# A change to a kernel

A Trainium2 kernel in raw Bass. Each change is traced through the code before it is run; then its result is given, and at the end why.

## The inputs

From the reference program:

~~~python
kernel_name = 'mk_prb_d1_jaxref_r8_ec2a3d'
~~~

The reference program's inputs, by name, type and shape:

~~~text
L0_attn_x: float32 [32, 256, 128]
L0_attn_w_down_q: float32 [64, 128]
L0_attn_w_down_kv: float32 [64, 128]
L0_attn_w_up_q: float32 [1024, 64]
L0_attn_w_up_k: float32 [1024, 64]
L0_attn_w_up_v: float32 [1024, 64]
L0_attn_w_out: float32 [128, 1024]
L0_attn_ln_scale: float32 [128]
L0_attn_ln_bias: float32 [128]
L0_ffn_W_fc: float32 [512, 128]
L0_ffn_W_proj: float32 [128, 512]
~~~

## The kernel

This version passes the check below. Parts that the changes do not touch are left out, as marked.

~~~python
from contextlib import ExitStack
import numpy as np
import concourse.bass as bass
from concourse import mybir
F32 = mybir.dt.float32
F32R = mybir.dt.float32r
ALU = mybir.AluOpType
ACT = mybir.ActivationFunctionType
AXIS_X = mybir.AxisListType.X
B, S, D = 32, 256, 128
H, DH, L = 16, 64, 64
F = 512
P = 128
TT = S // P
PAIRS = H // 2
STEPS = B * PAIRS
UNROLL = 2
BODY = UNROLL * PAIRS
# ... lines 19 to 28 stand in the diff
    return isinstance(n, int) and not 0 <= n < end
def spike_levels():
    f = np.float32
    def count(y):
# ... lines 33 to 38 left out
    levels = []
# ... lines 40 to 46 left out
def build(nc, x, wup, wdown, wkv_t, wv, wo_t, ln_cols, wfc_t, wproj_t, rope, ident, sel, out):
    ctx = ExitStack()
    with ctx:
        def sb(name, shape, dt=F32):
            return ctx.enter_context(nc.sbuf_tensor(name, shape, dt))
        def pb(name, shape):
# ... lines 53 to 70 stand in the diff
        xn_sb = sb("xn_sb", [P, 2, TT, D])
        z_sb = sb("z_sb", [P, TT, D])
        stats = sb("stats", [P, TT, 6])
# ... lines 74 to 77 left out
        shift = sb("shift", [P, 2, TT])
        h_t = sb("h_t", [P, S])
        xn_t = sb("xn_t", [P, S])
# ... lines 81 to 110 stand in the diff
        w_first, w_later = sem("w_first"), sem("w_later")
        x_loaded = [sem(f"x_loaded{i}") for i in range(2)]
        stored = [sem(f"stored{i}") for i in range(2)]
# ... lines 114 to 134 stand in the diff
        eps_ready, rstd_ready, shift_ready = sem("eps_ready"), sem("rstd_ready"), sem("shift_ready")
        xn_ready, z_ready = sem("xn_ready"), sem("z_ready")
        tr_ready, tr_evac = sem("tr_ready"), sem("tr_evac")
        cc_ready = sem("cc_ready")
# ... lines 139 to 156 stand in the diff
                eng.sem_inc(s, HEAD)
        first_loads = [
            (ln_sb[:, :], ln_cols), (ident_sb[:, :], ident), (wdown_sb[:, :], wdown),
            (wup_raw[0:L, :, :], wup), (wup_raw[L:P, :, :], wup), (wkv_sb[:, :], wkv_t),
# ... lines 161 to 168 stand in the diff
        out_v = out.rearrange("b (t p) d -> b p t d", p=P)
        block = ctx.enter_context(nc.Block())
        def run(eng, prologue, step):
# ... lines 172 to 184 left out
        def _(sp):
            def load_x(n, par):
                sp.dma_start(x_sb[:, par, :, :], x_v[n]).then_inc(x_loaded[par], 16)
# ... lines 188 to 199 stand in the diff
                    sp.dma_start(dst, src).then_inc(w_first, 16)
                load_x(1, 1)
                for dst, src in later_loads:
# ... lines 203 to 220 stand in the diff
        def _(pe):
# ... lines 222 to 228 stand in the diff
                    nc.tensor.matmul(bank, wup_hi[:, which, cols], rhs, start=True, stop=False)
                    last = nc.tensor.matmul(bank, wup_lo[:, which, cols], rhs, start=False, stop=True)
# ... lines 231 to 282 stand in the diff
                last.then_inc(ckv_mm, 1)
            def ffn_in(n, half):
                if isinstance(n, int) and n == 0:
                    pe.wait_ge(w_later, LATER_LOADED)
                if half == 0:
                    pe.wait_ge(ckv_ready, done(n))
                else:
                    pe.wait_ge(relu_done, done(2 * n))
                for j in range(2):
                    c = 2 * half + j
                    last = nc.tensor.matmul(ps_a[:, j * S:(j + 1) * S], wfc_sb[:, c * P:(c + 1) * P], xn_t[:, :],
                                            start=True, stop=True)
# ... lines 295 to 318 stand in the diff
                if c == 0:
                    pe.wait_ge(acc_ready, done(b - 1))
                else:
                    pe.wait_ge(u_norm, done(CHUNKS * b + c - 1))
                for j in range(2):
                    last = nc.tensor.matmul(ps_b[:, j * S:(j + 1) * S], sel_sb[:, 2 * c + j, :], rden_t[:, :],
                                            start=True, stop=True)
                last.then_inc(bc_ready, 1)
            def attention_out(b, c):
                if c == 0:
                    pe.wait_ge(u_norm, done(CHUNKS * b + CHUNKS - 1))
                for pair in (2 * c, 2 * c + 1):
                    last = nc.tensor.matmul(ps_b[:, 0:S], wvo_sb[:, pair, :], u_n[:, pair, :],
                                            start=(pair == 0), stop=(pair == PAIRS - 1))
                last.then_inc(out_part, 1)
            def transpose_sum(b):
# ... lines 335 to 342 stand in the diff
                    last = nc.tensor.transpose(ps_a[:, t * D:(t + 1) * D], acc_t[:, t * P:(t + 1) * P], ident_sb[:, :])
                last.then_inc(fin_ready, 1)
            def value_by_output():
                pe.wait_ge(w_later, LATER_LOADED)
                for half in range(2):
                    for j in range(PAIRS // 2):
# ... lines 349 to 392 stand in the diff
                transpose_inputs(0, 0)
                latents(0)
            def step(i, s):
                g, b0, p = i * BODY + s, s // PAIRS, s % PAIRS
# ... lines 397 to 436 stand in the diff
                    act.wait_ge(res_ready, done(n - 2))
                    act.wait_ge(tr_ready, done(n - 2))
                    dst, ready = xn_sb[:, par, :, :], xn_ready
                else:
                    act.wait_ge(tr_ready, done(n - 1))
                    dst, ready = z_sb[:, :, :], z_ready
                for t in range(TT):
                    last = nc.scalar.activation(dst[:, t, :], x_sb[:, par, t, :], ACT.Identity,
                                                bias=shift[:, which, t:t + 1], scale=rstd[:, which, t:t + 1])
                last.then_inc(ready, 1)
            def copy_inputs(n):
# ... lines 448 to 450 left out
                nc.scalar.copy(xn_t[:, :], ps_a[:, S:2 * S]).then_inc(tr_evac, 1)
            def copy_latents(n, par):
                act.wait_ge(ckv_mm, done(n))
                nc.scalar.copy(ckv[:, par, :, :], ps_a[:, 0:TT * L].rearrange("p (t l) -> p t l", t=TT))\
                    .then_inc(ckv_ready, 1)
            def relu(n, half):
# ... lines 457 to 472 stand in the diff
                    normalise(0, 0, which)
                copy_inputs(0)
            def step(i, s):
# ... lines 476 to 507 stand in the diff
        @block.vector
# ... lines 509 to 529 stand in the diff
                dve.wait_ge(rt_ready, done(b - 1))
                high = rden_hl[:, :, 0:H]
                nc.vector.tensor_copy(high, rden[:, :, :]).then_inc(rden_hi, 1)
                dve.wait_ge(rden_hi, done(b))
                nc.vector.tensor_tensor(rden_hl[:, :, H:2 * H], rden[:, :, :], high.bitcast(F32), ALU.subtract)\
                    .then_inc(rden_split, 1)
            def normalise_u(b, c):
                dve.wait_ge(bc_ready, done(CHUNKS * b + c))
                dve.wait_ge(u_evac, done(PAIRS * b + 2 * c + 1))
                if not outside(b - 1, B):
                    dve.wait_ge(out_part, done(CHUNKS * (b - 1) + c))
                nc.vector.tensor_tensor(u_n[:, 2 * c:2 * c + 2, :], u_raw[:, 2 * c:2 * c + 2, :],
                                        ps_b[:, :].rearrange("p (j s) -> p j s", j=2), ALU.mult).then_inc(u_norm, 1)
            def moments_of(n, par, i):
                dve.wait_ge(x_loaded[par], 16 * (i + 1))
                for t in range(TT):
                    last = nc.vector.bn_stats(stats[:, t, :], x_sb[:, par, t, :])
                last.then_inc(stats_ready, 1)
                dve.wait_ge(stats_ready, done(n))
                dve.wait_ge(shift_ready, done(n - 1))
                dve.sem_inc(dve_waited, 1)
                for t in range(TT):
                    last = nc.vector.bn_aggr(moments[:, t, :], stats[:, t, :])
                last.then_inc(moments_ready, 1)
            def split_latents(n, par):
                dve.wait_ge(cc_ready, done(n))
                for which in range(2):
                    rows = slice(which * L, (which + 1) * L)
                    last = nc.vector.tensor_copy(latent[rows, par, which, :], ps_a[rows, 0:S])
                last.then_inc(latent_hi, 1)
                dve.wait_ge(latent_hi, done(n))
                for which in range(2):
                    rows, other = slice(which * L, (which + 1) * L), slice((1 - which) * L, (2 - which) * L)
                    last = nc.vector.tensor_tensor(latent[other, par, which, :], ps_a[rows, 0:S],
                                                   latent[rows, par, which, :].bitcast(F32), ALU.subtract)
# ... lines 565 to 576 stand in the diff
                dve.wait_ge(out_part, done(CHUNKS * b + CHUNKS - 1))
                dve.wait_ge(lif, done(b * LIF_OPS + LIF_OPS - 1))
                dve.wait_ge(fin_ready, done(b - 1))
                nc.vector.scalar_tensor_tensor(acc_t[:, :], count[:, par, :], 1.0 / NUM_STEPS, ps_b[:, 0:S],
                                               ALU.mult, ALU.add).then_inc(acc_ready, 1)
            def finish(b, par, i):
                dve.wait_ge(fin_ready, done(b))
                dve.wait_ge(res_ready, done(b))
                dve.wait_ge(stored[par], 16 * (i + 1))
                nc.vector.tensor_tensor(out_sb[:, par, :, :].rearrange("p t d -> p (t d)"), ps_a[:, 0:TT * D],
                                        resid[:, par, :], ALU.add).then_inc(final_done, 1)
            def prologue():
                start_counters(dve, "dve")
                for par in range(2):
# ... lines 591 to 644 stand in the diff
                pool.sem_inc(pool_waited, 1)
                nc.gpsimd.tensor_scalar(var_eps[:, 0, :], moments[:, :, 1], LN_EPS, None, ALU.add)
                nc.gpsimd.tensor_scalar(var_eps[:, 1, :], moments[:, :, 1], 1.0 + LN_EPS, LN_EPS * LN_EPS,
                                        ALU.mult, ALU.add)
                nc.gpsimd.tensor_scalar(neg_mean[:, :], moments[:, :, 0], -1.0, None, ALU.mult).then_inc(eps_ready, 1)
# ... lines 650 to 657 left out
            def residual(b, par):
                pool.wait_ge(final_done, done(b - 2))
                pool.wait_ge(xn_ready, done(b))
                nc.gpsimd.tensor_tensor(resid[:, par, :], x_sb[:, par, :, :].rearrange("p t d -> p (t d)"),
                                        xn_sb[:, par, :, :].rearrange("p t d -> p (t d)"), ALU.add)\
                    .then_inc(res_ready, 1)
# ... lines 664 to 670 stand in the diff
                nc.gpsimd.memset(minus_half[:, :, :], -0.5).then_inc(setup_pool, 1)
                pool.wait_ge(setup_pool, 1)
                inverse_std(0)
# ... lines 674 to 687 stand in the diff
    inv_freq = 1.0 / base ** (np.arange(0, DH, 2, dtype=np.float32) / DH)
    freqs = np.outer(np.arange(S, dtype=np.float32), inv_freq)
    cos = np.concatenate([np.cos(freqs), np.cos(freqs)], -1)[:, ::2]
# ... lines 691 to 699 stand in the diff
        for h in range(2):
            for part in range(2):
                sel[part * H + 2 * pair + h, pair, h * L:(h + 1) * L] = 1.0
    return sel
def kernel(**inputs):
# ... lines 705 to 723 left out
    ins, args = {}, []
    for name, v in arrays.items():
        v = np.ascontiguousarray(v)
        ins[f"in_{name}"] = v
        args.append(nc.dram_tensor(f"in_{name}", v.shape, mybir.dt.from_np(v.dtype), kind="ExternalInput").ap())
    args.append(nc.dram_tensor("out", (B, S, D), F32, kind="ExternalOutput").ap())
# ... lines 730 to 732 left out
~~~

## The check

Each version is built for the chip and then run in the instruction-level simulator with its race detector on. The run must end, and the outputs must be finite and agree with the reference within bounds. A version can fail by a data race, a semaphore race, a deadlock, NaN or inf, wrong values, a read of memory that it has not written, or a refusal by the build. The simulator fills memory that was never written with NaN and refuses most reads of bytes that still belong to an earlier tile.

## Change 1, to the kernel above

~~~diff
--- before.py
+++ after.py
@@ -19,10 +19,12 @@
 FC = F // P
 LN_EPS = 1e-5
 BETA, THRESHOLD, NUM_STEPS = 0.9, 1.0, 5
-LEAD = {"project": 4, "add": 3, "scores": 2, "transpose": 1, "multiply": 0}
-FIRST = -6
+LEAD = {"project": 11, "rope": 9, "scores": 7, "turn": 6, "multiply": 0}
+FIRST = -LEAD["project"]
 CHUNKS = PAIRS // 2
-HEAD = 4
+GROUP = 4
+Q = P // 32
+HEAD = 8
 def done(n):
     return n + 1 + HEAD
 def outside(n, end):
@@ -53,18 +55,23 @@
             return ctx.enter_context(nc.psum_tensor(name, shape, F32))
         def sem(name):
             return ctx.enter_context(nc.semaphore(name))
-        wup_raw = sb("wup_raw", [P, 2, H * DH])
+        turned = sb("turned", [P, 2, Q, GROUP, S])
+        gathered = sb("gathered", [P, 2, Q, GROUP, 2, 2, TT, 32])
+        spare = [turned[:, c, :, :, :].rearrange("p q g s -> p (q g s)") for c in range(2)]
+        wup_raw = spare[0][:, 0:2 * H * DH].rearrange("p (w c) -> p w c", w=2)
+        sel_raw = spare[1][:, 0:PAIRS * P].rearrange("p (j c) -> p j c", j=PAIRS)
+        wv_sb = spare[1][:, 1024:1024 + PAIRS * L].rearrange("p (j c) -> p j c", j=PAIRS)
+        wo_sb = spare[1][:, 2048:2048 + PAIRS * D].rearrange("p (j c) -> p j c", j=PAIRS)
         wup_hi = sb("wup_hi", [P, 2, H * DH], F32R)
         wup_lo = sb("wup_lo", [P, 2, H * DH], F32R)
         wdown_sb = sb("wdown_sb", [P, 2 * L])
         wkv_sb = sb("wkv_sb", [P, L])
-        wv_sb = sb("wv_sb", [P, PAIRS, L])
-        wo_sb = sb("wo_sb", [P, PAIRS, D])
         wvo_sb = sb("wvo_sb", [P, PAIRS, D])
         ln_sb = sb("ln_sb", [P, 2])
         wfc_sb = sb("wfc_sb", [P, F])
         wproj_sb = sb("wproj_sb", [P, FC, D])
         rope_sb = sb("rope_sb", [P, 2, 2, S])
+        cos_sb, sin_sb = rope_sb[:, 0, :, :], rope_sb[:, 1, :, :]
         ident_sb = sb("ident_sb", [P, P])
         minus_half = sb("minus_half", [P, 2, TT])
         x_sb = sb("x_sb", [P, 2, TT, D])
@@ -81,30 +88,25 @@
         latent = sb("latent", [P, 2, 2, S], F32R)
         ckv = sb("ckv", [P, 2, TT, L])
         relu_sb = sb("relu_sb", [P, FC, S])
-        hidden = sb("hidden", [P, FC, S])
-        drive = sb("drive", [P, 2, S])
         count = sb("count", [P, 2, S])
         acc_t = sb("acc_t", [P, S])
         resid = sb("resid", [P, 2, TT * D])
         out_sb = sb("out_sb", [P, 2, TT, D])
-        cos_sin = sb("cos_sin", [P, 2, 2, 2, S])
-        sin_sw = sb("sin_sw", [P, 2, 2, S])
-        qk = sb("qk", [P, 2, 2, S])
+        raw = sb("raw", [P, 2, 2, 2, S])
+        partner = sb("partner", [P, 2, 2, 2, S])
+        qk = sb("qk", [P, 4, 2, S])
         neg_max = sb("neg_max", [P, 2, 2, TT])
         den = sb("den", [P, 2, TT, H])
         rden = sb("rden", [P, TT, H])
         rden_hl = sb("rden_hl", [P, TT, P], F32R)
         rden_t = sb("rden_t", [P, S], F32R)
-        sel_raw = sb("sel_raw", [P, PAIRS, P])
         sel_sb = sb("sel_sb", [P, PAIRS, P], F32R)
-        prob = sb("prob", [P, 2, 2, TT, S])
-        prob_t = sb("prob_t", [P, 2, 2, TT, S])
+        prob = sb("prob", [P, 2, Q, 2, 2, TT, 32])
         u_raw = sb("u_raw", [P, PAIRS, S])
         u_n = sb("u_n", [P, PAIRS, S])
         ps_qk = pb("ps_qk", [P, 2, S])
-        ps_s = [pb(f"ps_s{h}", [P, TT, S]) for h in range(2)]
-        ps_t = [pb(f"ps_t{h}", [P, TT, S]) for h in range(2)]
-        ps_u = pb("ps_u", [P, 512])
+        ps_s = pb("ps_s", [P, 2, 2, TT, S])
+        ps_u = pb("ps_u", [P, 2, S])
         ps_a = pb("ps_a", [P, 512])
         ps_b = pb("ps_b", [P, 512])
         levels = spike_levels()
@@ -114,21 +116,19 @@
         setup_dve = sem("setup_dve")
         setup_pool = sem("setup_pool")
         setup_pe = sem("setup_pe")
-        dve_waited, pool_waited = sem("dve_waited"), sem("pool_waited")
+        dve_waited, pool_waited, sp_waited = sem("dve_waited"), sem("pool_waited"), sem("sp_waited")
         up_ready = sem("up_ready")
-        rot_ready = sem("rot_ready")
+        cos_ready, raw_ready, sin_ready = sem("cos_ready"), sem("raw_ready"), sem("sin_ready")
         swapped = [sem(f"swapped{i}") for i in range(2)]
         rope_done = sem("rope_done")
-        s_ready = [sem(f"s_ready{h}") for h in range(2)]
-        max_ready = [sem(f"max_ready{h}") for h in range(2)]
-        exp_done = [sem(f"exp_done{h}") for h in range(2)]
+        s_ready, max_ready, exp_done = sem("s_ready"), sem("max_ready"), sem("exp_done")
         rden_ready, rden_hi, rden_split = sem("rden_ready"), sem("rden_hi"), sem("rden_split")
         rt_ready, rt_evac = sem("rt_ready"), sem("rt_evac")
         bc_ready, u_norm = sem("bc_ready"), sem("u_norm")
         out_part = sem("out_part")
         acc_ready, fin_ready = sem("acc_ready"), sem("fin_ready")
-        t_ready = [sem(f"t_ready{h}") for h in range(2)]
-        pt_ready = [sem(f"pt_ready{h}") for h in range(2)]
+        turn_done = sem("turn_done")
+        moved = [sem(f"moved{i}") for i in range(2)]
         u_ready = sem("u_ready")
         u_evac = sem("u_evac")
         stats_ready, moments_ready = sem("stats_ready"), sem("moments_ready")
@@ -139,18 +139,19 @@
         latent_hi, latent_split = sem("latent_hi"), sem("latent_split")
         ckv_mm, ckv_ready = sem("ckv_mm"), sem("ckv_ready")
         fc_ready, relu_done, sq_done = sem("fc_ready"), sem("relu_done"), sem("sq_done")
-        y_ready, drive_ready = sem("y_ready"), sem("drive_ready")
+        y_ready = sem("y_ready")
         res_ready = sem("res_ready")
         lif = sem("lif")
         final_done = sem("final_done")
         LIF_OPS = NUM_STEPS
         by_engine = {
-            "pe": [up_ready, *s_ready, *t_ready, u_ready, tr_ready, cc_ready, ckv_mm, fc_ready, y_ready,
+            "pe": [up_ready, s_ready, u_ready, tr_ready, cc_ready, ckv_mm, fc_ready, y_ready,
                    rt_ready, bc_ready, out_part, fin_ready],
-            "dve": [rot_ready, *max_ready, rden_ready, rden_hi, rden_split, stats_ready, moments_ready, latent_hi, latent_split, lif, u_norm, acc_ready, final_done],
-            "act": [u_evac, *exp_done, *pt_ready, tr_evac, ckv_ready, relu_done, drive_ready, rt_evac,
+            "dve": [cos_ready, max_ready, turn_done, rden_ready, rden_hi, rden_split, stats_ready, moments_ready,
+                    latent_hi, latent_split, lif, u_norm, acc_ready, final_done],
+            "act": [u_evac, raw_ready, exp_done, tr_evac, ckv_ready, relu_done, rt_evac,
                     xn_ready, z_ready],
-            "pool": [rope_done, eps_ready, rstd_ready, shift_ready, sq_done, res_ready],
+            "pool": [sin_ready, rope_done, eps_ready, rstd_ready, shift_ready, sq_done, res_ready],
         }
         def start_counters(eng, who):
             for s in by_engine[who]:
@@ -161,8 +162,8 @@
             (rope_sb[:, :, :, :], rope),
         ]
         later_loads = [
-            (wfc_sb[:, :], wfc_t), (wproj_sb[:, :, :], wproj_t), (wv_sb[:, :, :], wv), (wo_sb[:, :, :], wo_t),
-            (sel_raw[:, :, :], sel),
+            (wfc_sb[:, :], wfc_t), (wproj_sb[:, :, :], wproj_t), (wv_sb, wv), (wo_sb, wo_t),
+            (sel_raw, sel),
         ]
         FIRST_LOADED, LATER_LOADED = 16 * len(first_loads), 16 * len(later_loads)
         x_v = x.rearrange("b (t p) d -> b p t d", p=P)
@@ -188,12 +189,24 @@
             def store(b, par):
                 sp.wait_ge(final_done, done(b))
                 sp.dma_start(out_v[b], out_sb[:, par, :, :]).then_inc(stored[par], 16)
-            def exchange(g, s):
-                par = s % 2
-                sp.wait_ge(rot_ready, done(g))
+            def exchange(g, s, i):
+                duo = s // 2
+                sp.wait_ge(raw_ready, done(g))
+                sp.sem_inc(sp_waited, 1)
+                sp.wait_ge(rope_done, done(g - 4))
                 for odd in range(2):
-                    sp.dma_start(sin_sw[1 - odd::2, par, :, :], cos_sin[odd::2, par, 1, :, :])\
-                        .then_inc(swapped[par], 16)
+                    sp.dma_start(partner[1 - odd::2, duo % 2, :, :, :], raw[odd::2, duo % 2, :, :, :])\
+                        .then_inc(swapped[duo % 2], 16)
+            def move(g, s, half):
+                par = (s // GROUP) % 2
+                if half == 0:
+                    sp.wait_ge(turn_done, done(g))
+                    sp.sem_inc(sp_waited, 1)
+                    sp.wait_ge(u_ready, done(g - 2 * GROUP))
+                for rows in (2 * half, 2 * half + 1):
+                    for block_of in range(Q):
+                        sp.dma_start(gathered[32 * block_of:32 * block_of + 32, par, rows, :, :, :, :, :],
+                                     turned[32 * rows:32 * rows + 32, par, block_of, :, :]).then_inc(moved[par], 16)
             def prologue():
                 load_x(0, 0)
                 for dst, src in first_loads:
@@ -203,18 +216,19 @@
                     sp.dma_start(dst, src).then_inc(w_later, 16)
             def step(i, s):
                 g, b0, p = i * BODY + s, s // PAIRS, s % PAIRS
-                b, ahead = i * UNROLL + b0, LEAD["project"]
-                if not outside(g + ahead, STEPS):
-                    exchange(g + ahead, s + ahead)
-                if p == 1 and not outside(b, B):
-                    if not outside(b + 2, B):
-                        sp.wait_ge(res_ready, done(b))
-                        load_x(b + 2, b0)
-                    if not outside(b - 2, B):
-                        store(b - 2, b0)
+                b, ahead, turn = i * UNROLL + b0, LEAD["project"], LEAD["turn"]
+                if p == 0 and not outside(b, B) and not outside(b + 2, B):
+                    sp.wait_ge(res_ready, done(b))
+                    load_x(b + 2, b0)
+                if (s + ahead) % 2 == 1 and not outside(g + ahead, STEPS):
+                    exchange(g + ahead, s + ahead, i)
+                if (s + turn) % GROUP == GROUP - 1 and not outside(g + turn, STEPS):
+                    move(g + turn, s + turn, 0)
+                if (s + turn) % GROUP == 0 and not outside(g + turn - 1, STEPS):
+                    move(g + turn - 1, s + turn - 1, 1)
+                if p == 6 and not outside(b - 1, B):
+                    store(b - 1, 1 - b0)
             run(sp, prologue, step)
-            store(B - 2, (B - 2) % 2)
-            store(B - 1, (B - 1) % 2)
             for par in range(2):
                 sp.wait_ge(stored[par], 16 * (B // 2) + 16)
         @block.tensor
@@ -222,7 +236,7 @@
             def project(g, s, i):
                 if s % PAIRS == 0:
                     pe.wait_ge(latent_split, done(i * UNROLL + s // PAIRS))
-                pe.wait_ge(rot_ready, done(g - 1))
+                pe.wait_ge(raw_ready, done(g - 1))
                 cols = slice((s % PAIRS) * P, (s % PAIRS + 1) * P)
                 for which in range(2):
                     bank, rhs = ps_qk[:, which, :], latent[:, (s // PAIRS) % 2, which, :]
@@ -231,52 +245,44 @@
                 last.then_inc(up_ready, 1)
             def scores(g, s):
                 pe.wait_ge(rope_done, done(g))
-                for h in range(2):
-                    pe.wait_ge(exp_done[h], done(g - 1))
-                par = s % 2
+                pe.wait_ge(exp_done, done(g - 2))
                 for t in range(TT):
                     for h in range(2):
                         rows = slice(h * DH, (h + 1) * DH)
-                        mm = nc.tensor.matmul(ps_s[h][:, t, :], qk[rows, par, 0, t * P:(t + 1) * P],
-                                              qk[rows, par, 1, :], start=True, stop=True)
-                        if t == TT - 1:
-                            mm.then_inc(s_ready[h], 1)
-            def transpose_probs(g, s, h):
-                pe.wait_ge(exp_done[h], done(g))
-                pe.wait_ge(pt_ready[h], done(g - 1))
-                for kt in range(TT):
-                    for t in range(TT):
-                        last = nc.tensor.transpose(ps_t[h][:, kt, t * P:(t + 1) * P],
-                                                   prob[:, s % 2, h, t, kt * P:(kt + 1) * P], ident_sb[:, :])
-                last.then_inc(t_ready[h], 1)
+                        last = nc.tensor.matmul(ps_s[:, s % 2, h, t, :], qk[rows, s % 4, 0, t * P:(t + 1) * P],
+                                                qk[rows, s % 4, 1, :], start=True, stop=True)
+                last.then_inc(s_ready, 1)
             def weigh_latents(g, s, i):
                 if isinstance(g, int) and g == 0:
                     pe.wait_ge(setup_dve, 4)
-                for h in range(2):
-                    pe.wait_ge(pt_ready[h], done(g))
+                if s % GROUP == 0:
+                    pe.wait_ge(moved[(s // GROUP) % 2], (i * (BODY // GROUP // 2) + s // GROUP // 2 + 1) * 16 * Q * Q)
                 pe.wait_ge(u_evac, done(g - 1))
+                if s % PAIRS == 4:
+                    pe.wait_ge(rt_evac, done(i * UNROLL + s // PAIRS))
                 if s % PAIRS == 0:
                     pe.wait_ge(ckv_ready, done(i * UNROLL + s // PAIRS))
                 for kt in range(TT):
                     for h in range(2):
-                        last = nc.tensor.matmul(ps_u[h * L:(h + 1) * L, 0:S], ckv[:, (s // PAIRS) % 2, kt, :],
-                                                prob_t[:, s % 2, h, kt, :], start=(kt == 0), stop=(kt == TT - 1))
+                        last = nc.tensor.matmul(
+                            ps_u[h * L:(h + 1) * L, 0, :], ckv[:, (s // PAIRS) % 2, kt, :],
+                            gathered[:, (s // GROUP) % 2, :, s % GROUP, h, kt, :, :].rearrange("p i t r -> p t i r"),
+                            start=(kt == 0), stop=(kt == TT - 1))
                 last.then_inc(u_ready, 1)
             def transpose_inputs(n, par):
                 pe.wait_ge(xn_ready, done(n))
                 pe.wait_ge(z_ready, done(n))
-                pe.wait_ge(drive_ready, done(n - 1))
+                pe.wait_ge(relu_done, done(2 * (n - 1) + 1))
                 for src, at in ((z_sb[:, :, :], 0), (xn_sb[:, par, :, :], S)):
                     for t in range(TT):
                         last = nc.tensor.transpose(ps_a[:, at + t * P:at + (t + 1) * P], src[:, t, :], ident_sb[:, :])
                 last.then_inc(tr_ready, 1)
             def latents(n):
                 pe.wait_ge(tr_evac, done(n))
-                pe.wait_ge(rt_evac, done(n - 2))
                 nc.tensor.matmul(ps_a[:, 0:S], wdown_sb[:, :], h_t[:, :], start=True, stop=True).then_inc(cc_ready, 1)
             def latents_by_token(n):
                 pe.wait_ge(latent_split, done(n))
-                pe.wait_ge(final_done, done(n - 3))
+                pe.wait_ge(lif, done((n - 1) * LIF_OPS + LIF_OPS - 1))
                 for t in range(TT):
                     last = nc.tensor.matmul(ps_a[:, t * L:(t + 1) * L], h_t[:, t * P:(t + 1) * P], wkv_sb[:, :],
                                             start=True, stop=True)
@@ -295,24 +301,21 @@
                 last.then_inc(fc_ready, 1)
             def ffn_out(n, half):
                 if half == 0:
-                    pe.wait_ge(relu_done, done(2 * n + 1))
+                    pe.wait_ge(final_done, done(n - 2))
+                    if not outside(n + 1, B):
+                        pe.wait_ge(latent_split, done(n + 1))
                 pe.wait_ge(sq_done, done(2 * n + half))
                 for j in range(2):
                     c = 2 * half + j
-                    last = nc.tensor.matmul(ps_a[:, 0:S], wproj_sb[:, c, :], hidden[:, c, :],
+                    last = nc.tensor.matmul(ps_a[:, 0:S], wproj_sb[:, c, :], relu_sb[:, c, :],
                                             start=(c == 0), stop=(c == FC - 1))
                 if half == 1:
                     last.then_inc(y_ready, 1)
             def transpose_rden(b):
                 pe.wait_ge(rden_split, done(b))
-                if not outside(b + 2, B):
-                    pe.wait_ge(tr_evac, done(b + 2))
-                elif not outside(b + 1, B):
-                    pe.wait_ge(drive_ready, done(b + 1))
-                else:
-                    pe.wait_ge(final_done, done(b - 2))
+                pe.wait_ge(u_evac, done(PAIRS * b + 3))
                 for t in range(TT):
-                    last = nc.tensor.transpose(ps_a[:, t * P:(t + 1) * P], rden_hl[:, t, :].bitcast(F32), ident_sb[:, :])
+                    last = nc.tensor.transpose(ps_u[:, 1, t * P:(t + 1) * P], rden_hl[:, t, :].bitcast(F32), ident_sb[:, :])
                 last.then_inc(rt_ready, 1)
             def broadcast_rden(b, c):
                 pe.wait_ge(rt_evac, done(b))
@@ -335,8 +338,8 @@
                 pe.wait_ge(acc_ready, done(b))
                 if not outside(b + 3, B):
                     pe.wait_ge(latent_split, done(b + 3))
-                elif not outside(b + 1, B):
-                    pe.wait_ge(rt_evac, done(b + 1))
+                elif not outside(b + 2, B):
+                    pe.wait_ge(relu_done, done(2 * (b + 2) + 1))
                 else:
                     pe.wait_ge(final_done, done(b - 1))
                 for t in range(TT):
@@ -349,44 +352,35 @@
                         pair = half * PAIRS // 2 + j
                         for h in range(2):
                             rows = slice(h * DH, (h + 1) * DH)
-                            last = nc.tensor.matmul((ps_u, ps_b)[half][h * L:(h + 1) * L, j * D:(j + 1) * D],
+                            last = nc.tensor.matmul((ps_u[:, :, :].rearrange("p j s -> p (j s)"), ps_b)[half][h * L:(h + 1) * L, j * D:(j + 1) * D],
                                                     wv_sb[rows, pair, :], wo_sb[rows, pair, :],
                                                     start=True, stop=True)
                 last.then_inc(setup_pe, 1)
             def extras(b, b0, p):
                 n = b + 1
                 if not outside(n, B):
-                    if isinstance(b, int) and b == -1:
-                        if p == 2:
-                            latents_by_token(n)
-                            ffn_in(n, 0)
-                        elif p == 3:
-                            ffn_in(n, 1)
-                            value_by_output()
-                        elif p == 4:
-                            ffn_out(n, 0)
-                            ffn_out(n, 1)
-                    elif p == 0:
+                    if p == 0:
                         latents_by_token(n)
                     elif p in (1, 2):
                         ffn_in(n, p - 1)
-                    elif p in (3, 4):
-                        ffn_out(n, p - 3)
+                    elif p == 6:
+                        ffn_out(n, 1)
                 if not outside(b + 2, B):
-                    if p == 5:
+                    if p == 3:
                         transpose_inputs(b + 2, b0)
-                    elif p == 6:
+                    elif p == 4:
                         latents(b + 2)
                 if not outside(b - 1, B):
-                    if p < 3:
-                        broadcast_rden(b - 1, p + 1)
-                    elif p < 7:
-                        attention_out(b - 1, p - 3)
-                if p == 7:
-                    if not outside(b, B):
-                        broadcast_rden(b, 0)
-                    if not outside(b - 1, B):
+                    if p == 0:
+                        broadcast_rden(b - 1, 3)
+                    elif p < 5:
+                        attention_out(b - 1, p - 1)
+                    elif p == 5:
                         transpose_sum(b - 1)
+                if p >= 5 and not outside(b, B):
+                    broadcast_rden(b, p - 5)
+                if p == 3 and isinstance(b, int) and b == -1:
+                    value_by_output()
             def prologue():
                 start_counters(pe, "pe")
                 pe.wait_ge(w_first, FIRST_LOADED)
@@ -397,40 +391,44 @@
                 b = i * UNROLL + b0
                 if not outside(g + LEAD["scores"], STEPS):
                     scores(g + LEAD["scores"], s + LEAD["scores"])
-                if p == 6 and not outside(b, B):
+                if p == 4 and not outside(b, B):
                     transpose_rden(b)
-                if not outside(g + LEAD["transpose"], STEPS):
-                    for h in range(2):
-                        transpose_probs(g + LEAD["transpose"], s + LEAD["transpose"], h)
+                extras(b, b0, p)
                 if not outside(g + LEAD["project"], STEPS):
                     project(g + LEAD["project"], s + LEAD["project"], i)
-                extras(b, b0, p)
+                if p == 5 and not outside(b + 1, B):
+                    ffn_out(b + 1, 0)
                 if not outside(g, STEPS):
                     weigh_latents(g, s, i)
             run(pe, prologue, step)
         @block.scalar
         def _(act):
-            def exponentials(g, s, h, i):
-                act.wait_ge(max_ready[h], done(g))
-                act.wait_ge(t_ready[h], done(g - 2))
+            def exponentials(g, s, i):
+                act.wait_ge(max_ready, done(g))
+                act.wait_ge(turn_done, done(g - 2))
                 bpar, pair = (s // PAIRS) % 2, s % PAIRS
-                if pair == 0 and h == 0:
+                if pair == 0:
                     act.wait_ge(rden_ready, done(i * UNROLL + s // PAIRS - 2))
-                for t in range(TT):
-                    last = nc.scalar.activation(prob[:, s % 2, h, t, :], ps_s[h][:, t, :], ACT.Exp,
-                                                bias=neg_max[:, s % 2, h, t:t + 1],
-                                                accum_out=den[:, bpar, t, 2 * pair + h:2 * pair + h + 1])
-                last.then_inc(exp_done[h], 1)
-            def copy_transposed(g, s, h):
-                act.wait_ge(t_ready[h], done(g))
-                act.wait_ge(u_ready, done(g - 2))
-                nc.scalar.copy(prob_t[:, s % 2, h, :, :], ps_t[h][:, :, :]).then_inc(pt_ready[h], 1)
+                for h in range(2):
+                    for t in range(TT):
+                        last = nc.scalar.activation(
+                            prob[:, s % 2, :, h, :, t, :].rearrange("p j k c -> p k j c"),
+                            ps_s[:, s % 2, h, t, :].rearrange("p (k j c) -> p k j c", k=2, j=Q), ACT.Exp,
+                            bias=neg_max[:, s % 2, h, t:t + 1],
+                            accum_out=den[:, bpar, t, 2 * pair + h:2 * pair + h + 1])
+                last.then_inc(exp_done, 1)
+            def copy_projected(g, s, i):
+                duo = s // 2
+                act.wait_ge(cos_ready, done(g))
+                if s % 2 == 0 and not outside(g - 4, STEPS):
+                    act.wait_ge(swapped[duo % 2], (i * (BODY // 4) + duo // 2) * 32)
+                nc.scalar.copy(raw[:, duo % 2, s % 2, :, :], ps_qk[:, :, :]).then_inc(raw_ready, 1)
             def copy_u(g, s, i):
                 act.wait_ge(u_ready, done(g))
                 b, pair = i * UNROLL + s // PAIRS, s % PAIRS
                 if pair % 2 == 0 and not outside(b - 1, B):
                     act.wait_ge(u_norm, done(CHUNKS * (b - 1) + pair // 2))
-                nc.scalar.copy(u_raw[:, pair, :], ps_u[:, 0:S]).then_inc(u_evac, 1)
+                nc.scalar.copy(u_raw[:, pair, :], ps_u[:, 0, :]).then_inc(u_evac, 1)
             def normalise(n, par, which):
                 act.wait_ge(shift_ready, done(n))
                 if which == 0:
@@ -457,16 +455,11 @@
                 act.wait_ge(fc_ready, done(2 * n + half))
                 nc.scalar.activation(relu_sb[:, 2 * half:2 * half + 2, :],
                                      ps_a[:, :].rearrange("p (c s) -> p c s", c=2), ACT.Relu).then_inc(relu_done, 1)
-            def copy_y(n, par):
-                act.wait_ge(y_ready, done(n))
-                if not outside(n - 2, B):
-                    act.wait_ge(lif, done((n - 2) * LIF_OPS + LIF_OPS - 1))
-                nc.scalar.copy(drive[:, par, :], ps_a[:, 0:S]).then_inc(drive_ready, 1)
             def copy_rden(b):
                 act.wait_ge(rt_ready, done(b))
                 if not outside(b - 1, B):
                     act.wait_ge(bc_ready, done(CHUNKS * (b - 1) + CHUNKS - 1))
-                nc.scalar.copy(rden_t[:, :], ps_a[:, 0:S]).then_inc(rt_evac, 1)
+                nc.scalar.copy(rden_t[:, :], ps_u[:, 1, :]).then_inc(rt_evac, 1)
             def prologue():
                 start_counters(act, "act")
                 for which in range(2):
@@ -476,32 +469,23 @@
                 g, b0, p = i * BODY + s, s // PAIRS, s % PAIRS
                 b = i * UNROLL + b0
                 n, par = b + 1, (b0 + 1) % 2
-                if p == 6 and not outside(b, B):
+                if p == 4 and not outside(b, B):
                     copy_rden(b)
                 if not outside(g + LEAD["scores"], STEPS):
-                    for h in range(2):
-                        exponentials(g + LEAD["scores"], s + LEAD["scores"], h, i)
-                if not outside(g + LEAD["transpose"], STEPS):
-                    for h in range(2):
-                        copy_transposed(g + LEAD["transpose"], s + LEAD["transpose"], h)
+                    exponentials(g + LEAD["scores"], s + LEAD["scores"], i)
                 if not outside(n, B):
-                    if isinstance(n, int) and n == 0:
-                        if p == 2:
-                            copy_latents(n, par)
-                            relu(n, 0)
-                        elif p == 3:
-                            relu(n, 1)
-                    elif p == 0:
+                    if p == 0:
                         copy_latents(n, par)
                     elif p in (1, 2):
                         relu(n, p - 1)
-                    if p == 4:
-                        copy_y(n, par)
                 if not outside(b + 2, B):
-                    if p in (3, 4):
-                        normalise(b + 2, b0, p - 3)
-                    elif p == 5:
+                    if p == 2:
+                        normalise(b + 2, b0, 0)
+                        normalise(b + 2, b0, 1)
+                    elif p == 3:
                         copy_inputs(b + 2)
+                if not outside(g + LEAD["project"], STEPS):
+                    copy_projected(g + LEAD["project"], s + LEAD["project"], i)
                 if not outside(g, STEPS):
                     copy_u(g, s, i)
             run(act, prologue, step)
@@ -509,21 +493,24 @@
         def _(dve):
             def rotate(g, s):
                 dve.wait_ge(up_ready, done(g))
-                dve.wait_ge(rope_done, done(g - 2))
-                for which in range(2):
-                    last = nc.vector.tensor_tensor(
-                        cos_sin[:, s % 2, :, which, :],
-                        ps_qk[:, which, :].unsqueeze(1).to_broadcast([P, 2, S]),
-                        rope_sb[:, which, :, :], ALU.mult)
-                last.then_inc(rot_ready, 1)
-            def row_max(g, s, h):
-                dve.wait_ge(s_ready[h], done(g))
-                dve.wait_ge(exp_done[h], done(g - 2))
-                nc.vector.tensor_reduce(neg_max[:, s % 2, h, :], ps_s[h][:, :, :], AXIS_X, ALU.max,
-                                        negate=True).then_inc(max_ready[h], 1)
+                dve.wait_ge(s_ready, done(g - 4))
+                nc.vector.tensor_tensor(qk[:, s % 4, :, :], ps_qk[:, :, :], cos_sb, ALU.mult).then_inc(cos_ready, 1)
+            def row_max(g, s):
+                dve.wait_ge(s_ready, done(g))
+                dve.wait_ge(exp_done, done(g - 2))
+                nc.vector.tensor_reduce(neg_max[:, s % 2, :, :], ps_s[:, s % 2, :, :, :], AXIS_X, ALU.max,
+                                        negate=True).then_inc(max_ready, 1)
+            def turn(g, s, i):
+                par = (s // GROUP) % 2
+                dve.wait_ge(exp_done, done(g))
+                if s % GROUP == 0 and not outside(g - 2 * GROUP, STEPS):
+                    dve.wait_ge(moved[par], (i * (BODY // GROUP // 2) + s // GROUP // 2) * 16 * Q * Q)
+                    dve.sem_inc(dve_waited, 1)
+                nc.vector.transpose(turned[:, par, :, s % GROUP, :],
+                                    prob[:, s % 2, :, :, :, :, :].rearrange("p j h k t c -> p j (h k t c)"))\
+                    .then_inc(turn_done, 1)
             def invert_sums(b, b0):
-                for h in range(2):
-                    dve.wait_ge(exp_done[h], done(PAIRS * b + PAIRS - 1))
+                dve.wait_ge(exp_done, done(PAIRS * b + PAIRS - 1))
                 dve.wait_ge(rden_split, done(b - 1))
                 nc.vector.reciprocal(rden[:, :, :], den[:, b0, :, :]).then_inc(rden_ready, 1)
                 dve.wait_ge(rden_ready, done(b))
@@ -565,12 +552,12 @@
                 last.then_inc(latent_split, 1)
             def integrate(b, par, k):
                 if k == 0:
-                    dve.wait_ge(drive_ready, done(b))
+                    dve.wait_ge(y_ready, done(b))
                     dve.wait_ge(acc_ready, done(b - 2))
-                    ins = nc.vector.tensor_scalar(count[:, par, :], drive[:, par, :], levels[0], None, ALU.is_gt)
+                    ins = nc.vector.tensor_scalar(count[:, par, :], ps_a[:, 0:S], levels[0], None, ALU.is_gt)
                 else:
                     dve.wait_ge(lif, done(b * LIF_OPS + k - 1))
-                    ins = nc.vector.scalar_tensor_tensor(count[:, par, :], drive[:, par, :], levels[k],
+                    ins = nc.vector.scalar_tensor_tensor(count[:, par, :], ps_a[:, 0:S], levels[k],
                                                          count[:, par, :], ALU.is_gt, ALU.add)
                 ins.then_inc(lif, 1)
             def add_spikes(b, par):
@@ -591,54 +578,59 @@
                     dve.sem_inc(stored[par], 16)
                 moments_of(0, 0, 0)
                 dve.wait_ge(w_first, FIRST_LOADED)
-                nc.vector.tensor_copy(wup_hi[:, :, :], wup_raw[:, :, :]).then_inc(setup_dve, 1)
+                nc.vector.tensor_copy(wup_hi[:, :, :], wup_raw).then_inc(setup_dve, 1)
                 dve.wait_ge(setup_dve, 1)
-                nc.vector.tensor_tensor(wup_lo[:, :, :], wup_raw[:, :, :], wup_hi[:, :, :].bitcast(F32),
+                nc.vector.tensor_tensor(wup_lo[:, :, :], wup_raw, wup_hi[:, :, :].bitcast(F32),
                                         ALU.subtract).then_inc(setup_dve, 1)
                 split_latents(0, 0)
                 nc.vector.memset(rden_hl[:, :, :].bitcast(F32), 0.0)
             def copy_value_by_output():
                 dve.wait_ge(setup_pe, 1)
-                nc.vector.tensor_copy(sel_sb[:, :, :], sel_raw[:, :, :]).then_inc(setup_dve, 1)
-                nc.vector.tensor_copy(wvo_sb[:, 0:PAIRS // 2, :], ps_u[:, :].rearrange("p (j d) -> p j d", d=D))
+                nc.vector.tensor_copy(sel_sb[:, :, :], sel_raw).then_inc(setup_dve, 1)
+                nc.vector.tensor_copy(wvo_sb[:, 0:PAIRS // 2, :], ps_u[:, :, :].rearrange("p j s -> p (j s)").rearrange("p (j d) -> p j d", d=D))
                 nc.vector.tensor_copy(wvo_sb[:, PAIRS // 2:PAIRS, :],
                                       ps_b[:, :].rearrange("p (j d) -> p j d", d=D)).then_inc(setup_dve, 1)
             def step(i, s):
                 g, b0, p = i * BODY + s, s // PAIRS, s % PAIRS
                 b = i * UNROLL + b0
-                if p == 6 and not outside(b, B):
+                if p == 5 and not outside(b - 1, B):
+                    add_spikes(b - 1, 1 - b0)
+                if not outside(g + LEAD["scores"], STEPS):
+                    row_max(g + LEAD["scores"], s + LEAD["scores"])
+                if p == 1 and not outside(b, B):
                     invert_sums(b, b0)
-                if not outside(g + LEAD["scores"], STEPS):
-                    for h in range(2):
-                        row_max(g + LEAD["scores"], s + LEAD["scores"], h)
-                if p == 7 and not outside(b - 1, B):
-                    add_spikes(b - 1, 1 - b0)
-                if not outside(b, B):
-                    if p < LIF_OPS:
-                        integrate(b, b0, p)
+                if p == 5 and not outside(b - 1, B):
+                    finish(b - 1, 1 - b0, i - 1 + b0)
+                if not outside(g + LEAD["turn"], STEPS):
+                    turn(g + LEAD["turn"], s + LEAD["turn"], i)
+                if not outside(g + LEAD["project"], STEPS):
+                    rotate(g + LEAD["project"], s + LEAD["project"])
+                if p == 0:
+                    if not outside(b - 1, B):
+                        normalise_u(b - 1, 3)
+                    if not outside(b + 2, B):
+                        moments_of(b + 2, b0, i + 1)
                 elif p == 3 and isinstance(b, int) and b == -1:
                     copy_value_by_output()
-                if p == 2 and not outside(b + 2, B):
-                    moments_of(b + 2, b0, i + 1)
-                if not outside(g + LEAD["project"], STEPS):
-                    rotate(g + LEAD["project"], s + LEAD["project"])
-                if p < 3 and not outside(b - 1, B):
-                    normalise_u(b - 1, p + 1)
-                if p == 6 and not outside(b + 2, B):
+                elif p == 4 and not outside(b + 2, B):
                     split_latents(b + 2, b0)
-                if p == 7:
+                elif p >= 5:
                     if not outside(b, B):
-                        normalise_u(b, 0)
-                    if not outside(b - 1, B):
-                        finish(b - 1, 1 - b0, i - 1 + b0)
+                        normalise_u(b, p - 5)
+                    if p >= 6 and not outside(b + 1, B):
+                        for k in ((0, 1), (2, 3, 4))[p - 6]:
+                            integrate(b + 1, 1 - b0, k)
             run(dve, prologue, step)
         @block.gpsimd
         def _(pool):
             def add_rotated(g, s, i):
-                pool.wait_ge(swapped[s % 2], (i * (BODY // 2) + s // 2 + 1) * 32)
-                pool.wait_ge(s_ready[1], done(g - 2))
-                nc.gpsimd.tensor_tensor(qk[:, s % 2, :, :], cos_sin[:, s % 2, 0, :, :], sin_sw[:, s % 2, :, :],
-                                        ALU.add).then_inc(rope_done, 1)
+                duo = s // 2
+                pool.wait_ge(swapped[duo % 2], (i * (BODY // 4) + duo // 2 + 1) * 32)
+                other = partner[:, duo % 2, s % 2, :, :]
+                nc.gpsimd.tensor_tensor(other, other, sin_sb, ALU.mult).then_inc(sin_ready, 1)
+                pool.wait_ge(sin_ready, done(g))
+                pool.wait_ge(cos_ready, done(g))
+                nc.gpsimd.tensor_tensor(qk[:, s % 4, :, :], qk[:, s % 4, :, :], other, ALU.add).then_inc(rope_done, 1)
             def inverse_std(n):
                 pool.wait_ge(moments_ready, done(n))
                 pool.wait_ge(shift_ready, done(n - 1))
@@ -664,7 +656,7 @@
             def square(n, half):
                 pool.wait_ge(relu_done, done(2 * n + half))
                 c = slice(2 * half, 2 * half + 2)
-                nc.gpsimd.tensor_tensor(hidden[:, c, :], relu_sb[:, c, :], relu_sb[:, c, :], ALU.mult)\
+                nc.gpsimd.tensor_tensor(relu_sb[:, c, :], relu_sb[:, c, :], relu_sb[:, c, :], ALU.mult)\
                     .then_inc(sq_done, 1)
             def prologue():
                 start_counters(pool, "pool")
@@ -674,14 +666,14 @@
             def step(i, s):
                 g, b0, p = i * BODY + s, s // PAIRS, s % PAIRS
                 b = i * UNROLL + b0
-                if p == 3 and not outside(b + 2, B):
+                if p == 1 and not outside(b + 2, B):
                     inverse_std(b + 2)
-                if not outside(g + LEAD["add"], STEPS):
-                    add_rotated(g + LEAD["add"], s + LEAD["add"], i)
-                if p == 0 and not outside(b, B):
-                    residual(b, b0)
-                if not outside(b + 1, B) and p in (2, 3):
+                if not outside(g + LEAD["rope"], STEPS):
+                    add_rotated(g + LEAD["rope"], s + LEAD["rope"], i)
+                if p in (2, 3) and not outside(b + 1, B):
                     square(b + 1, p - 2)
+                if p == 6 and not outside(b + 1, B):
+                    residual(b + 1, 1 - b0)
             run(pool, prologue, step)
 def rope_tables():
     base = 10000.0
@@ -691,9 +683,9 @@
     sin = np.concatenate([np.sin(freqs), np.sin(freqs)], -1)[:, ::2]
     d = np.arange(P) % DH
     sign = np.where(d % 2 == 0, -1.0, 1.0).astype(np.float32)[:, None]
-    one = np.stack([cos[:, d // 2].T, sin[:, d // 2].T * -sign], 1).astype(np.float32)
+    one = np.stack([cos[:, d // 2].T, sin[:, d // 2].T * sign], 1).astype(np.float32)
     scale = np.float32(1.0 / np.sqrt(DH))
-    return np.ascontiguousarray(np.stack([one * scale, one], 1))
+    return np.ascontiguousarray(np.stack([one * scale, one], 2))
 def head_selectors():
     sel = np.zeros((P, PAIRS, P), np.float32)
     for pair in range(PAIRS):
~~~

### Trace

1. The diff, in order.
 - Constants: LEAD becomes 11/9/7/6/0, FIRST = -11, HEAD = 8; GROUP and Q are 4.
 - Buffers: `turned`, `gathered`, `raw`, `partner` are new. wup_raw, sel_raw, wv_sb, wo_sb become views of `turned`. `hidden`, `drive`, `prob_t`, `cos_sin`, `sin_sw` go. `qk` gets four slots.
 - PSUM: ps_s joins both parities, ps_t goes, and ps_u is `[P, 2, S]`.
 - Semaphores: cos_ready, raw_ready, sin_ready, turn_done, moved, sp_waited.
 - SP: `exchange` per duo, new `move`, `store` inside the loop.
 - PE: probability transposes removed, new schedule, `transpose_rden` into ps_u.
 - ACT: `exponentials` and `copy_projected`; `copy_y` removed.
 - DVE: `rotate`, `turn`, LIF read from ps_a.
 - Pool: in-place rope and in-place square.
 - Host: rope layout and sign.

2. Space. PSUM: ps_qk 1 bank, ps_s 2·2·2·256·4 = 8 KiB = 4 banks, ps_u, ps_a, ps_b 1 each: 8 of 8. SBUF: removals total 49152 bytes per partition; additions are turned 32768, gathered 32768, raw, partner and new prob 8192 each, qk +4096 = 94208. Net growth is 44 KiB. The named buffers then come to roughly 165 KiB against about 208 usable, which leaves tens of KiB.

3. Are the aliased views overwritten too soon? Each `spare` holds 4096 words: sel 0–1023, wv 1024–1535, wo 2048–3071. Half 0 is first written by turn(0) at g=-6; its reader, the wup split, is in the DVE prologue. Half 1 is first written by turn(4) at g=-2 (b=-1, p=6). PE reads wv/wo at p=3 after `w_later`, DVE waits `setup_pe` and copies sel_raw at p=3. Both reads precede the write.

4. Head counts. The lowest new index is `u_ready, done(g - 2 * GROUP)` with g=3: done(-5) = 4, below the starting 8. final_done(-2) is 7. No early wait goes negative or hangs.

5. Rope. `exchange` at odd g waits raw_ready(g) and rope_done(g-4), the last of duo-2, so `partner` is free. Two DMAs add 32. Pool waits `(i*4 + duo//2 + 1) * 32`: for g=0, i=-1, s=16, duo=8, giving 32. ACT's reuse wait takes the same count without the +1, so raw of duo-2 has been read. A later increment of one swapped semaphore follows raw_ready, hence follows ACT's wait, and rope_done, hence Pool's. qk reuse waits s_ready(g-4). The old sign was applied at the source as -sign(d); after the partition swap that equals sign at the destination. Stacking on axis 2 gives [P, cos/sin, q/k, S], as cos_sb and sin_sb read it.

6. Does the block transpose deliver the right layout? ACT stores key 128k+32j+c of query row 32r+q at prob[32r+q, j, h, k, t, c]. The DVE transpose works on 32×32 blocks, as the Trainium skill states for VectorE, so turned[32r+c, j, slot, h, k, t, q]. The move puts block (r, j) at gathered[32j+c, r, slot, h, k, t, q]. `"p i t r -> p t i r"` yields queries 128t+32i+r and partition = key within tile kt. Correct.

7. Legality. The transpose has equal [P,4,256] operands, SBUF to SBUF, with dims divisible by 32. The move DMA pairs a [32,4,2,2,2,32] view with [32,4,256]: the same order and count, contiguous past partition, though ranks differ; whether the builder objects is not printed. The moving operand has three free dims of 256 elements in all. DVE rotate has one PSUM input. GpSimd touches SBUF only.

8. moved. Sixteen DMAs of 16 make 256 = 16·Q·Q. weigh(0) waits 256 on moved[0]; group 2 waits 512. move of the next same-parity group waits u_ready(g-8), so PE has passed its wait and finished reading. turn at s%4==0 waits the previous same-parity total; that DVE wait precedes turn_done, for which SP waits before its next increments. Neither overwrite nor ambiguous count appears.

9. ps_a through batch b, n=b+1. p0: latents_by_token waits lif of n-1. p1, p2: ffn_in behind ckv_ready and relu_done. p3: transpose_inputs behind relu_done(2n+1). p4: latents behind tr_evac. p5: transpose_sum behind latent_split(b+2), finish, then ffn_out behind final_done(b-1). p6: second half, y_ready. p6–p7: integrate reads the bank. Nothing writes ps_a between the two ffn halves, so has_written survives.

10. Does the tail lose an order? transpose_sum(B-2) waits acc_ready(B-2) and final_done(B-3). integrate(B-1) stands earlier in the DVE queue than that add_spikes; the Trainium skill calls VectorE strict FIFO, and acc_ready is attached to the later instruction. For B-3 the relu_done(2(B-1)+1) wait covers ACT's read.

11. ps_u bank. `transpose_rden` waits u_evac(8b+3), weigh at pair 4 waits rt_evac(b), and ACT runs copy_rden before that step's copy_u. PE and ACT never overlap there, and no kt accumulation is open when the transpose clears bits. ps_b: broadcasts c=0..2 at p5–p7 and c=3 at p0 wait acc_ready or u_norm; attention runs p1–p4 uninterrupted.

12. Deadlock at the tight step p=5. DVE add_spikes needs out_part from PE p4; PE transpose_sum needs acc_ready; DVE finish needs fin_ready; PE project for pair 0 of b+2 needs latent_split from DVE p4; DVE rotate then follows; ffn_out needs final_done. No cycle. At p4, cc_ready comes from PE extras before project, and DVE rotates before split_latents; project(pair 7) needs no new latent. Closed.

13. x_sb reload. load_x(b+2) waits res_ready(b); residual waits only xn_ready, but Pool's square(b) before it waited relu_done, whose chain passes through transpose_inputs' z_ready. The z read is therefore over. Stores: final_done(B-1) lands at b=B p5, the store at p6, and the final 272 is reached if the omitted run loop still covers those steps, as the old finish at p7 required. Square in place: PE waits sq_done, and the next relu waits fc_ready issued after those matmuls.

14. The traced orders and layouts hold. The riskiest new access is the gathered read by weigh_latents, closed by `pe.wait_ge(moved[...], ... * 16 * Q * Q)`. The remaining doubt is builder acceptance of the differently ranked DMA views and the three-dimensional transpose. The forecast is a pass.

Verdict before the run: it passes the check (chance of passing: 72 in 100).

### Result

The version passed the check. It also gave the right result on a Trainium2 chip.

## Why change 1 passed

A near version failed with a data race:

~~~text
PsumBankConflict: PSUM bank conflict (core 0): DVE READ(ps_qk) and the earlier Activation READ(ps_qk) both use PSUM bank 0, partitions 0-31, and nothing orders them: the earlier instruction is Activation instruction #7 and engine DVE is only synchronized with Activation instructions through #6.
Prior Instruction I-1867 : ACT TensorCopy wait:S[up_ready]>=9 out=[dt.float32@raw_set:[[2048, 128], [1, 512]]] in=[dt.float32@ps_qk_set:[[512, 128], [1, 512]]]  update:S[raw_ready]++1
[cut]
~~~

From that version to this one (the hunks that bear on the fault; 20 others are left out):

~~~diff
--- before.py
+++ after.py
@@ -235,5 +237,4 @@
                 if s % PAIRS == 0:
                     pe.wait_ge(latent_split, done(i * UNROLL + s // PAIRS))
-                pe.wait_ge(cos_ready, done(g - 1))
                 pe.wait_ge(raw_ready, done(g - 1))
                 cols = slice((s % PAIRS) * P, (s % PAIRS + 1) * P)
@@ -421,5 +420,5 @@
             def copy_projected(g, s, i):
                 duo = s // 2
-                act.wait_ge(up_ready, done(g))
+                act.wait_ge(cos_ready, done(g))
                 if s % 2 == 0 and not outside(g - 4, STEPS):
                     act.wait_ge(swapped[duo % 2], (i * (BODY // 4) + duo // 2) * 32)
~~~

The most exposed place is bank `ps_qk`: two engines now read it. `rotate` on DVE multiplies it by `cos_sb`, and `copy_projected` on ACT copies it to `raw`. `ps_qk` is `[P, 2, S]` in F32, 2 KiB, so one bank. The Trainium skill's PSUM page says ScalarE and VectorE touching one bank and quadrant at once collide even when both only read.

The near version's copy waited `up_ready, done(g)`, the same increment that releases `rotate`. The message shows exactly this: a TensorCopy waiting `up_ready>=9`, which is `done(0)`, with its read of `ps_qk` unordered against a DVE read of bank 0.

This version waits `act.wait_ge(cos_ready, done(g))`. `rotate` puts that increment on its multiply, so the ACT read starts after the DVE read ends.

The next trip closes the other way. `project` waits `raw_ready, done(g - 1)` before it rewrites the bank, and the next `rotate` waits that projection's `up_ready`. The near version's extra `cos_ready` wait in `project` could go, because `raw_ready(g-1)` now implies `cos_ready(g-1)`.

The near version differs in many other lines. Its printed message concerns only this pair, so it says nothing about the rest.

The trace in hindsight. The forecast was right, but the trace never examined the two readers of `ps_qk`. Step 5 follows `raw`, `partner` and `qk`, and step 14 names the `gathered` read as riskiest; the order the near version lacked is not in it.

Step 2, "removals total 49152" and "Net growth is 44 KiB": the removed buffers sum to 53248 bytes, so growth is 94208 - 53248 = 40960, 40 KiB. The printed buffers come to about 170 KiB, not "roughly 165".

Step 13, "residual waits only xn_ready": it also has `pool.wait_ge(final_done, done(b - 2))`. The closure through `square` stands.

Step 13's end leaned on the left-out `run` body. The pass settles the doubt over the differently ranked DMA views and the transpose.

To carry over. When a change gives a PSUM bank a second reader on another engine, check that one reader waits for the other's completion and not merely for the matmul that feeds both, and that the next write waits for the last reader.
